# Decoder layer: self-attention, sixteen-head cross-attention and gated mixture of eight experts

A Trainium2 kernel in raw Bass, and a series of changes to it. Each change is traced through the code, then its result is given.

The kernel takes the batch in chunks of `NB` = 4 sequences of 128 tokens, and each `body(c, ...)` after the first interleaves the attention of chunk `c` with the 32 expert steps of chunk `c - 1`. The Tensor engine does products and transposes into eight PSUM banks, the Scalar and Vector engines evacuate and normalise, the Pool engine does masking, powers and expert sums, and the sync queue moves data. Several SBUF names share bytes: `x3T` is `cT`, `x3n` is `OT`, and `w_stage` covers the first eight of the nine slices of `work`, which later hold `h_full`, `Gb`, `yt`, `yacc` and one half of `x2`. Each engine runs its own instruction stream. The order between them comes only from semaphore waits; after the setup, most of their counts grow with the chunk, block, unit or expert step.

## The inputs

The reference program's inputs, by name, type and shape:

~~~text
x: float32 [32, 128, 128]
ctx_1024: float32 [32, 128, 128]
L0_attn_W_query: float32 [128, 128]
L0_attn_W_key: float32 [128, 128]
L0_attn_W_value: float32 [128, 128]
L0_xattn_w_q: float32 [128, 128]
L0_xattn_b_q: float32 [128]
L0_xattn_w_k: float32 [128, 128]
L0_xattn_b_k: float32 [128]
L0_xattn_w_v: float32 [128, 128]
L0_xattn_b_v: float32 [128]
L0_xattn_w_o: float32 [128, 128]
L0_xattn_b_o: float32 [128]
L0_ffn_gate_w: float32 [8, 128]
L0_ffn_w1: float32 [8, 128, 512]
L0_ffn_b1: float32 [8, 512]
L0_ffn_w2: float32 [8, 512, 128]
L0_ffn_b2: float32 [8, 128]
~~~

## The kernel

This version passes the check below. Parts that the changes do not touch are left out, as marked.

~~~python
from contextlib import ExitStack
import concourse.bass as bass
from concourse import mybir
F32 = mybir.dt.float32
F32R = mybir.dt.float32r
BF16 = mybir.dt.bfloat16
U32 = mybir.dt.uint32
ALU = mybir.AluOpType
ACT = mybir.ActivationFunctionType
AX_X = mybir.AxisListType.X
P = 128
NB = 4
TOK = NB * P
HEADS = 16
DH = P // HEADS
GROUPS = 4
HPG = HEADS // GROUPS
UNITS = NB * GROUPS
EXPERTS = 8
KF = 4
STEPS = EXPERTS * KF
RING = 3
LAG = 2
AHEAD = 5
MASKED = -1e30
EPS = 1e-5
SECOND_BANK = (1, 3)
W_STEPS = tuple(range(5, 13)) + tuple(range(20, 28))
NORM_UNIT = 5
A_STEPS = 15
def wait(eng, sem, value):
    if not isinstance(value, int) or value > 0:
        eng.wait_ge(sem, value)
def before(p, n, ring):
    return STEPS * p + max(n - ring + 1, 0)
def decoder_layer(nc, x, ctx_in, Wq_s, Wk_s, Wv_s, w_q, b_q, w_k, b_k, w_v, b_v, w_o, b_o,
                  gate_w, w1, b1, w2, b2, out):
    B = x.shape[0]
    CHUNKS = B // NB
    SCALE_S = float(P) ** -0.5
    SCALE_X = float(DH) ** -0.5
    x_v = x.rearrange("(c b) p d -> c p b d", b=NB)
    ctx_v = ctx_in.rearrange("(c b) p d -> c p b d", b=NB)
    out_v = out.rearrange("(c b) p d -> c p b d", b=NB)
    with ExitStack() as stack:
        def sb(name, shape, dt=F32):
            return stack.enter_context(nc.sbuf_tensor(name, shape, dt))
        def sem(name):
            return stack.enter_context(nc.semaphore(name))
        identf = sb("identf", [P, P])
        identb = sb("identb", [P, P], BF16)
        maskb = sb("maskb", [P, P], BF16)
        head_rows = sb("head_rows", [P, HEADS], BF16)
        expert_rows = sb("expert_rows", [P, EXPERTS], F32R)
        q_hi_sel = sb("q_hi_sel", [P, GROUPS, P], F32R)
        q_lo_sel = sb("q_lo_sel", [P, GROUPS, P], F32R)
        k_hi_sel = sb("k_hi_sel", [P, GROUPS, P], F32R)
        k_lo_sel = sb("k_lo_sel", [P, GROUPS, P], F32R)
        minus_half = sb("minus_half", [P, NB])
        expert_no = sb("expert_no", [P, EXPERTS])
        Aqk = sb("Aqk", [P, P])
        wvs = sb("wvs", [P, P])
        wqx = sb("wqx", [P, P])
        wkx = sb("wkx", [P, P])
        wvx = sb("wvx", [P, P])
        wo = sb("wo", [P, P])
        gw = sb("gw", [P, EXPERTS])
        cols = sb("cols", [P, 64])
        bv = sb("bv", [P, P])
        bo = sb("bo", [P, P])
        w1_hi = sb("w1_hi", [P, EXPERTS, TOK], F32R)
        w1_lo = sb("w1_lo", [P, EXPERTS, TOK], F32R)
        w2_hi = sb("w2_hi", [P, EXPERTS, KF, P], F32R)
        w2_lo = sb("w2_lo", [P, EXPERTS, KF, P], F32R)
        B1, B2, GW, BQ, BK = 0, STEPS, STEPS + 8, STEPS + 16, STEPS + 17
        X = sb("X", [P, 2, NB, P])
        C = sb("C", [P, NB, P])
        xn = sb("xn", [P, NB, P])
        PTs = xn
        xnT = sb("xnT", [P, TOK])
        cT = sb("cT", [P, TOK])
        x3T = cT
        Vs = C
        PT = sb("PT", [P, 2, TOK])
        Ps, GT = PT[:, 0, :], PT[:, 1, :]
        V4 = sb("V4", [P, NB, P])
        qk_hi = sb("qk_hi", [P, TOK], F32R)
        qk_lo = sb("qk_lo", [P, TOK], F32R)
        Kst = sb("Kst", [P, GROUPS, TOK], F32R)
        Qst = sb("Qst", [P, GROUPS, TOK], F32R)
        Kbd = sb("Kbd", [P, 2, GROUPS, HPG, P], F32R)
        Qbd = sb("Qbd", [P, 2, GROUPS, HPG, P], F32R)
        Vpad = sb("Vpad", [P, 2, HEADS, P])
        smx = sb("smx", [P, NB])
        nmx = sb("nmx", [P, NB])
        sden = sb("sden", [P, NB])
        srden = sb("srden", [P, NB])
        mx = sb("mx", [P, 2, HEADS])
        mcol = sb("mcol", [P, P], BF16)
        mT = sb("mT", [P, 2, P], BF16)
        rden = sb("rden", [P, HEADS])
        On = sb("On", [P, P])
        OT = sb("OT", [P, P])
        x3n = OT
        st1 = sb("st1", [P, NB, 6])
        mv1 = sb("mv1", [P, NB, 2])
        ve1 = sb("ve1", [P, NB])
        rs1 = sb("rs1", [P, NB])
        st3 = sb("st3", [P, 6])
        mv3 = sb("mv3", [P, 2])
        ve3 = sb("ve3", [P, 1])
        rs3 = sb("rs3", [P, 1])
        x3_hi = sb("x3_hi", [P, 2, TOK], F32R)
        x3_lo = sb("x3_lo", [P, 2, TOK], F32R)
        h_hi = sb("h_hi", [P, RING, TOK], F32R)
        h_lo = sb("h_lo", [P, RING, TOK], F32R)
        work = sb("work", [P, 7 + 2, TOK])
        h_full, Gb, yt, yacc = work[:, 0:RING, :], work[:, 3:5, :], work[:, 5, :], work[:, 6, :]
        x2 = work[:, 7:9, :].rearrange("p a (b d) -> p a b d", b=NB)
        w_stage = work[:, 0:EXPERTS, :]
        lg = sb("lg", [P, NB, EXPERTS])
        ex = sb("ex", [P, NB, EXPERTS])
        top = sb("top", [P, NB, 8])
        topi = sb("topi", [P, NB, 8], U32)
        topf = sb("topf", [P, NB, 8])
        is1 = sb("is1", [P, NB, EXPERTS])
        is2 = sb("is2", [P, NB, EXPERTS])
        gden = sb("gden", [P, NB])
        grden = sb("grden", [P, NB])
        gate = sb("gate", [P, NB, EXPERTS])
        gcol = sb("gcol", [P, P + (NB - 1) * 2 * EXPERTS])
        gT = sb("gT", [P, TOK], F32R)
        def pb(name):
            return stack.enter_context(nc.psum_tensor(name, [P, TOK], F32))
        pS, pT0, pT1, pO, pG, pH0, pH1, pY = (pb(n) for n in ("pS", "pT0", "pT1", "pO", "pG", "pH0", "pH1", "pY"))
        pT = (pT0, pT1)
        pH = (pH0, pH1)
        pG_b = pG[:, 0:P // 2].bitcast(BF16)
        zeroed, selected, bd_zeroed, rows_in, wts_in, w1_in, w2_in = (
            sem(n) for n in ("zeroed", "selected", "bd_zeroed", "rows_in", "wts_in", "w1_in", "w2_in"))
        cast_done, setup_T, setup_cp, aqk_ps, aqk_ready, w_hi, w_lo, vpad_init, sel_step = (
            sem(n) for n in ("cast_done", "setup_T", "setup_cp", "aqk_ps", "aqk_ready", "w_hi", "w_lo", "vpad_init", "sel_step"))
        x_in, c_in, out_done = sem("x_in"), sem("c_in"), sem("out_done")
        kbd_in = (sem("kbd_in0"), sem("kbd_in1"))
        qbd_in = (sem("qbd_in0"), sem("qbd_in1"))
        (ln_stat, ln_agg, ln_ve, ln_rstd, xn_ready, xT_ps, cT_ps, g_ps, vs_ps, k_ps, vx_ps, ss_ps, st_kps,
         xnT_ready, cT_ready, gt_ready, vs_ready, khi_ready, klo_ready, vx_ready, smax_done, nmx_ready, p_ready,
         kst_a, kst_d, pt_ps, pts_ready, pvs_ps, srden_done, x1_done, x1b_ready, q_ps, qst_ps, qst_a, qst_d) = (
            sem(n) for n in (
                "ln_stat", "ln_agg", "ln_ve", "ln_rstd", "xn_ready", "xT_ps", "cT_ps", "g_ps", "vs_ps", "k_ps",
                "vx_ps", "ss_ps", "kst_ps", "xnT_ready", "cT_ready", "gt_ready", "vs_ready", "qkhi_ready",
                "qklo_ready", "vx_ready", "smax_done", "nmx_ready", "p_ready", "kst_a", "kst_d", "pt_ps",
                "pts_ready", "pvs_ps", "srden_done", "x1_done", "x1b_ready", "q_ps", "qst_ps", "qst_a", "qst_d"))
        kst_ps, qkhi_ready, qklo_ready = st_kps, khi_ready, klo_ready
        (s_ps, max_done, m_hi, mcol_ready, mT_ps, mT_ready, st_ps, exp_done, keep_done, vpad_ready, pv_ps,
         o_rec, on_ready, ot_ps, ot_ready, wo_ps, x2_done, st3_done, mv3_done, ve3_done, rs3_done, x3n_ready,
         x3T_ps, x3hi_ready, x3T_ready, x3_ready) = (
            sem(n) for n in (
                "s_ps", "max_done", "m_hi", "mcol_ready", "mT_ps", "mT_ready", "st_ps", "exp_done", "keep_done",
                "vpad_ready", "pv_ps", "o_rec", "on_ready", "ot_ps", "ot_ready", "wo_ps", "x2_done", "st3_done",
                "mv3_done", "ve3_done", "rs3_done", "x3n_ready", "x3T_ps", "x3hi_ready", "x3T_ready", "x3_ready"))
        (lg_ps, lg_copied, top_done, topi_done, ex_in_done, ex_done, topf_done, gate_step, gcol_ready, gT_ps,
         gT_ready, gb_ps, gb_ready, up_ps, relu_done, lo_ready, dn_ps, y_scaled, y_added, oT_ps, out_ready) = (
            sem(n) for n in (
                "lg_ps", "lg_copied", "top_done", "topi_done", "ex_in_done", "ex_done", "topf_done", "gate_step",
                "gcol_ready", "gT_ps", "gT_ready", "gb_ps", "gb_ready", "up_ps", "relu_done", "lo_ready", "dn_ps",
                "y_scaled", "y_added", "oT_ps", "out_ready"))
        block = stack.enter_context(nc.Block())
        def wait_apart(eng, sem, value):
            if not isinstance(value, int):
                value = eng.to_reg(value)
                eng.wait_ge(selected, 1)
            wait(eng, sem, value)
        def X_of(c):
            return X[:, bass.ds(c % 2, 1), :, :].rearrange("p a b d -> p (a b) d")
        def cols_of(t, b):
            return t[:, b * P:(b + 1) * P]
        def tiles(t):
            return t[:, :].rearrange("p (b n) -> p b n", b=NB)
        @block.sync
        def _(sp):
            sp.dma_start(X[:, 0, :, :], x_v[0]).then_inc(x_in, 16)
            wts = ((Gb[:, 0, 0:P], Wq_s), (Gb[:, 0, P:2 * P], Wk_s), (wvs[:, :], Wv_s), (wqx[:, :], w_q),
                   (wkx[:, :], w_k), (wvx[:, :], w_v), (wo[:, :], w_o), (bv[:, :], b_v.partition_broadcast(P)),
                   (bo[:, :], b_o.partition_broadcast(P)))
            for dst, src in wts:
                sp.dma_start(dst, src).then_inc(wts_in, 16)
            sp.wait_ge(zeroed, 1)
            small = Gb[:, 0, 2 * P:3 * P]
            rows = ((B1, b1.rearrange("e (k p) -> (e k) p", p=P)), (B2, b2), (GW, gate_w),
                    (BQ, b_q.rearrange("(a n) -> a n", a=1)), (BK, b_k.rearrange("(a n) -> a n", a=1)))
            for r, src in rows:
                sp.dma_start(small[r:r + src.shape[0], :], src).then_inc(rows_in, 16)
            sp.dma_start(C[:, :, :], ctx_v[0]).then_inc(c_in, 16)
            sp.wait_ge(cast_done, 1)
            sp.wait_ge(aqk_ps, 1)
            sp.dma_start(w_stage, w1.rearrange("e h f -> h e f")).then_inc(w1_in, 16)
            def spread(bd, st, slot, b, done):
                for j in range(HPG):
                    sp.dma_start(bd[32 * j:32 * j + 32, slot, :, j, :].bitcast(F32),
                                 st[32 * j:32 * j + 32, :, b * P:(b + 1) * P].bitcast(F32)).then_inc(done[slot], 16)
            def transfers(c, last, experts):
                if not last:
                    wait_apart(sp, x2_done, NB * c)
                    sp.dma_start(X_of(c + 1), x_v[bass.ds(c + 1, 1)].rearrange("a p b d -> p (a b) d")).then_inc(x_in, 16)
                if not experts:
                    sp.wait_ge(bd_zeroed, 1)
                wait_apart(sp, kst_a, 2 * c + 2)
                wait_apart(sp, kst_d, 2 * c + 2)
                wait_apart(sp, s_ps, UNITS * c)
                spread(Kbd, Kst, 0, 0, kbd_in)
                spread(Kbd, Kst, 1, 1, kbd_in)
                wait_apart(sp, pvs_ps, c + 1)
                if not last:
                    sp.dma_start(C[:, :, :], ctx_v[bass.ds(c + 1, 1)].rearrange("a p b d -> p (a b) d")).then_inc(c_in, 16)
                wait_apart(sp, qst_a, 2 * c + 2)
                wait_apart(sp, qst_d, 2 * c + 2)
                wait_apart(sp, st_ps, UNITS * c)
                spread(Qbd, Qst, 0, 0, qbd_in)
                spread(Qbd, Qst, 1, 1, qbd_in)
                if not experts:
                    sp.wait_ge(w_lo, EXPERTS)
                    sp.dma_start(w_stage.rearrange("p e (k n) -> p e k n", k=KF),
                                 w2.rearrange("e (k p) h -> p e k h", p=P)).then_inc(w2_in, 16)
                wait_apart(sp, s_ps, UNITS * c + 4)
                spread(Kbd, Kst, 0, 2, kbd_in)
                wait_apart(sp, s_ps, UNITS * c + 8)
# ... lines 228 to 234 left out
            def store(p):
                wait_apart(sp, out_ready, p + 1)
                src = x2[:, bass.ds((p + 1) % 2, 1), :, :].rearrange("p a b d -> p (a b) d")
                sp.dma_start(out_v[bass.ds(p, 1)].rearrange("a p b d -> p (a b) d"), src).then_inc(out_done, 16)
            transfers(0, False, False)
            transfers(1, False, True)
# ... lines 241 to 246 left out
        def _(pool):
            pool.memset(Gb[:, 0, 2 * P:3 * P], 0.0).then_inc(zeroed, 1)
            pool.memset(identf[:, :], 0.0)
            pool.memset(maskb[:, :], 0.0)
# ... lines 251 to 253 left out
            pool.memset(yacc[:, :], 0.0)
            pool.memset(V4[:, :, :], 0.0)
            pool.memset(minus_half[:, :], -0.5)
            for e in range(EXPERTS):
# ... lines 258 to 265 left out
            pick = ((PT[:, 0, :], slice(0, 2)), (PT[:, 1, :], slice(2, 4)),
                    (yacc[:, :], slice(0, 4, 2)),
                    (V4[:, :, :].rearrange("p b n -> p (b n)"), slice(1, 4, 2)))
            for t, copies in pick:
                v = t.rearrange("p (h i d) -> p h i d", h=HEADS, d=DH)[:, :, copies, :]
# ... lines 271 to 282 left out
            pool.wait_ge(sel_step, 5)
            pool.memset(smx[:, :], 0.0).then_inc(selected, 1)
            def power(ve, rs, n):
                return pool.tensor_tensor(rs, ve, minus_half[:, 0:n], ALU.pow)
            def fill_vpad(c, b):
                wait_apart(pool, pv_ps, UNITS * c + GROUPS * (b - 1))
                wait_apart(pool, vx_ready, c + 1)
                w = P + 2 * DH
                for half in range(2):
                    flat = Vpad[:, b % 2, 8 * half:8 * half + 8, :].rearrange("p h n -> p (h n)")
                    vals = V4[:, b, 64 * half:64 * half + 64].rearrange("p (h d) -> p h d", d=DH)
                    pool.tensor_copy(flat[:, 0:7 * w].rearrange("p (h n) -> p h n", n=w)[:, :, 0:DH], vals[:, 0:7, :])
                    ins = pool.tensor_copy(flat[:, 7 * w:7 * w + DH], vals[:, 7, :])
                ins.then_inc(vpad_ready, 1)
            def keep_causal(c, u):
                wait_apart(pool, exp_done, UNITS * c + u + 1)
                v = PT[:, u % 2, :].rearrange("p (h q) -> p h q", h=HPG)
                pool.affine_select(out=v, in_=v, compare_op=ALU.is_ge, fill=0.0, base=0,
                                   pattern=[[0, HPG], [1, P]], channel_multiplier=-1).then_inc(keep_done, 1)
            def expert_step(p, n):
                e, r = divmod(n - 6, KF)
                if r == 0 and 1 <= e < EXPERTS:
                    pool.wait_ge(y_scaled, EXPERTS * p + e + 1)
                    pool.tensor_tensor(yacc[:, :], yacc[:, :], yt[:, :], ALU.add).then_inc(y_added, 1)
                    pool.wait_ge(y_added, (EXPERTS - 1) * p + e)
            def third_power(c, b):
                pool.wait_ge(ve3_done, NB * c + b + 1)
                power(ve3[:, :], rs3[:, :], 1).then_inc(rs3_done, 1)
            def norm_power(i):
                pool.wait_ge(ln_ve, i)
                power(ve1[:, :], rs1[:, :], NB).then_inc(ln_rstd, 1)
            def body(c, last, experts):
                p = c - 1
                def step(n):
                    if experts:
                        expert_step(p, n)
# ... lines 319 to 331 left out
                for u in range(UNITS):
# ... lines 333 to 336 left out
                    if g == 2 and b >= 1:
                        third_power(c, b - 1)
                    if u == NORM_UNIT + 1 and not last:
                        norm_power(2 * c + 3)
                    step(A_STEPS + u)
# ... lines 342 to 347 left out
            pool.memset(Kbd[:, :, :, :, :].bitcast(F32), 0.0)
            pool.memset(Qbd[:, :, :, :, :].bitcast(F32), 0.0).then_inc(bd_zeroed, 1)
            body(0, False, False)
            body(1, False, True)
# ... lines 352 to 357 left out
        def _(act):
            def copy(dst, src):
                return act.activation(dst, src, ACT.Copy)
# ... lines 361 to 373 left out
            def gates_T(p):
                act.wait_ge(gT_ps, p + 1)
                wait(act, gb_ps, EXPERTS * p)
                copy(gT[:, :], pG[:, :]).then_inc(gT_ready, 1)
            def stack_evac(dst, ps, done, c):
                for g in (0, 2):
                    act.wait_ge(ps, GROUPS * c + g + 1)
                    copy(dst[:, g, :], pT0[:, :]).then_inc(done, 1)
                    yield
            def third_T(c, b):
                act.wait_ge(x3T_ps, NB * c + b + 1)
                wait(act, oT_ps, c - 1)
                copy(x3_hi[:, bass.ds(c % 2, 1), b * P:(b + 1) * P].rearrange("p a n -> p (a n)"),
                     pG[:, 0:P]).then_inc(x3hi_ready, 1)
            def first_T(c):
                act.wait_ge(xT_ps, 2 * c + 1)
                copy(xnT[:, :], pT0[:, :]).then_inc(xnT_ready, 1)
            def gates_exp(p):
                act.wait_ge(ex_in_done, p + 1)
                act.activation(ex[:, :, :], ex[:, :, :], ACT.Exp).then_inc(ex_done, 1)
            def weights_hi(n):
                e = n % EXPERTS
                act.wait_ge(w1_in if n < EXPERTS else w2_in, 16)
                dst = w1_hi[:, e] if n < EXPERTS else w2_hi[:, e].rearrange("p k n -> p (k n)")
                copy(dst, w_stage[:, e, :]).then_inc(w_hi, 1)
            def body(c, last, experts):
                p = c - 1
                def step(n):
                    if experts:
                        expert_step(p, n)
                    elif n in W_STEPS:
                        weights_hi(W_STEPS.index(n))
# ... lines 406 to 421 left out
                next(kst)
                if experts:
                    gates_T(p)
                step(2)
                next(kst)
                step(3)
                act.wait_ge(pt_ps, c + 1)
                copy(PTs[:, :, :].rearrange("p b n -> p (b n)"), pO[:, :]).then_inc(pts_ready, 1)
                for n in range(4, 9):
                    step(n)
                act.wait_ge(xT_ps, 2 * c + 2)
                copy(xnT[:, :], pO[:, :]).then_inc(xnT_ready, 1)
                step(9)
                act.wait_ge(q_ps, c + 1)
                act.wait_ge(kst_ps, GROUPS * (c + 1))
                act.activation(qk_hi[:, :], pT0[:, :], ACT.Identity, bias=cols[:, BQ:BQ + 1]).then_inc(qkhi_ready, 1)
                step(10)
                qst = stack_evac(Qst, qst_ps, qst_a, c)
                wait(act, s_ps, UNITS * c)
                next(qst)
                step(11)
                next(qst)
                step(12)
                step(13)
                step(14)
                def m_T(b):
                    act.wait_ge(mT_ps, NB * c + b + 1)
                    wait(act, st_ps, UNITS * c + GROUPS * (b - 1))
                    copy(mT[:, b % 2, :], pG_b).then_inc(mT_ready, 1)
                def o_T(b):
                    act.wait_ge(ot_ps, NB * c + b + 1)
                    wait(act, x3T_ps, NB * c + b)
                    copy(OT[:, :], pG[:, 0:P]).then_inc(ot_ready, 1)
                m_T(0)
                for u in range(UNITS):
                    b, g = divmod(u, GROUPS)
                    act.wait_ge(st_ps, UNITS * c + u + 1)
                    wait(act, pv_ps, UNITS * c + u - 1)
                    act.activation(PT[:, u % 2, :], pT[u % 2][:, :], ACT.Exp, scale=SCALE_X).then_inc(exp_done, 1)
                    if g == 0 and b >= 2:
                        third_T(c, b - 2)
                    if g == 1 and b >= 1:
                        o_T(b - 1)
                    if g == 3 and b + 1 < NB:
                        m_T(b + 1)
                    step(A_STEPS + u)
                third_T(c, NB - 2)
                step(31)
                o_T(NB - 1)
                if not last:
                    first_T(c + 1)
                third_T(c, NB - 1)
            act.wait_ge(cast_done, 1)
            first_T(0)
            body(0, False, False)
            body(1, False, True)
            with act.Fori(2, CHUNKS - 1) as c:
                body(c, False, True)
            body(CHUNKS - 1, True, True)
            gates_exp(CHUNKS - 1)
            gates_T(CHUNKS - 1)
            for n in range(STEPS):
                expert_step(CHUNKS - 1, n)
        @block.vector
        def _(dve):
            dve.wait_ge(selected, 1)
            dve.tensor_copy(identb[:, :], identf[:, :])
            for t, src in ((q_hi_sel, PT[:, 0, :]), (q_lo_sel, PT[:, 1, :]),
                           (k_hi_sel, yacc[:, :]),
                           (k_lo_sel, V4[:, :, :].rearrange("p b n -> p (b n)"))):
                dve.tensor_copy(t[:, :, :].rearrange("p g n -> p (g n)"), src)
            dve.tensor_copy(expert_rows[:, :], Gb[:, 1, 0:EXPERTS]).then_inc(cast_done, 1)
            def norm_stats(src, i):
                for b in range(NB):
                    ins = dve.bn_stats(st1[:, b, :], src[:, b, :])
                ins.then_inc(ln_stat, 1)
                wait_apart(dve, ln_stat, i)
                for b in range(NB):
                    ins = dve.bn_aggr(mv1[:, b, :], st1[:, b, :])
                ins.then_inc(ln_agg, 1)
                dve.wait_ge(ln_agg, i)
                dve.tensor_scalar(ve1[:, :], mv1[:, :, 1], EPS, None, ALU.add).then_inc(ln_ve, 1)
            def norm_apply(src, i):
                dve.wait_ge(ln_rstd, i)
                for b in range(NB):
                    ins = dve.tensor_scalar(xn[:, b, :], src[:, b, :], mv1[:, b, 0:1], rs1[:, b:b + 1],
                                            ALU.subtract, ALU.mult)
                ins.then_inc(xn_ready, 1)
# ... lines 510 to 515 left out
            norm_apply(X_of(0), 1)
            dve.wait_ge(aqk_ps, 1)
            dve.tensor_copy(Aqk[:, :], pH1[:, 0:P]).then_inc(aqk_ready, 1)
            def weights_lo(n):
                e = n % EXPERTS
                hi, lo = (w1_hi[:, e], w1_lo[:, e]) if n < EXPERTS else (
                    t[:, e].rearrange("p k n -> p (k n)") for t in (w2_hi, w2_lo))
                dve.wait_ge(w_hi, n + 1)
                dve.tensor_tensor(lo, w_stage[:, e, :], hi.bitcast(F32), ALU.subtract).then_inc(w_lo, 1)
            def vpad_constants():
                dve.memset(Vpad[:, :, :, :], 0.0).then_inc(setup_cp, 1)
                dve.wait_ge(setup_cp, 2)
                for s in range(2):
                    for h in range(HEADS):
                        c0 = 2 * DH * (h % 8) + DH
                        ins = dve.memset(Vpad[:, s, h, c0:c0 + DH], 1.0)
                ins.then_inc(vpad_init, 1)
            def expert_scale(p, e):
                dve.wait_ge(dn_ps, STEPS * p + KF * (e + 1))
                dve.wait_ge(gb_ready, EXPERTS * p + e + 1)
                if e == 0:
                    wait(dve, oT_ps, p)
                else:
                    wait(dve, y_added, (EXPERTS - 1) * p + e - 1)
                dve.scalar_tensor_tensor(out=(yacc if e == 0 else yt)[:, :], in0=pY[:, :],
                                         scalar=cols[:, B2 + e:B2 + e + 1], in1=Gb[:, e % 2, :],
                                         op0=ALU.add, op1=ALU.mult).then_inc(y_scaled, 1)
            def expert_step(p, n):
                e, r = divmod(n - LAG - KF + 1, KF)
                if r == 0 and e >= 0:
                    expert_scale(p, e)
                if n < STEPS:
                    dve.wait_ge(relu_done, STEPS * p + n + 1)
                    wait(dve, dn_ps, before(p, n, RING))
                    dve.tensor_tensor(h_lo[:, n % RING, :], h_full[:, n % RING, :], h_hi[:, n % RING, :].bitcast(F32),
                                      ALU.subtract).then_inc(lo_ready, 1)
            def out_add(p):
                dve.wait_ge(oT_ps, p + 1)
                v = x2[:, bass.ds((p + 1) % 2, 1), :, :].rearrange("p a b d -> p (a b d)")
                dve.tensor_tensor(v, pG[:, :], v, ALU.add).then_inc(out_ready, 1)
            def third_x2(c, b):
                v = x2[:, bass.ds((c + 1) % 2, 1), b, :].rearrange("p a d -> p (a d)")
                dve.wait_ge(wo_ps, NB * c + b + 1)
                dve.wait_ge(x1b_ready, c + 1)
                if b == 0:
                    wait(dve, out_done, 16 * (c - 1))
                dve.tensor_tensor(v, pG[:, 0:P], X_of(c)[:, b, :], ALU.add).then_inc(x2_done, 1)
                wait_apart(dve, x2_done, NB * c + b + 1)
                dve.bn_stats(st3[:, :], v).then_inc(st3_done, 1)
                wait_apart(dve, st3_done, NB * c + b + 1)
                dve.bn_aggr(mv3[:, :], st3[:, :]).then_inc(mv3_done, 1)
                dve.wait_ge(mv3_done, NB * c + b + 1)
                dve.tensor_scalar(ve3[:, :], mv3[:, 1:2], EPS, None, ALU.add).then_inc(ve3_done, 1)
            def third_norm(c, b):
                dve.wait_ge(rs3_done, NB * c + b + 1)
                wait(dve, x3T_ps, NB * c + b)
                v = x2[:, bass.ds((c + 1) % 2, 1), b, :].rearrange("p a d -> p (a d)")
                dve.tensor_scalar(x3n[:, :], v, mv3[:, 0:1], rs3[:, :], ALU.subtract, ALU.mult).then_inc(x3n_ready, 1)
            def third_T(c, b):
                dve.wait_ge(x3T_ps, NB * c + b + 1)
                dve.wait_ge(x3hi_ready, NB * c + b + 1)
                dve.tensor_copy(x3T[:, b * P:(b + 1) * P], pG[:, 0:P]).then_inc(x3T_ready, 1)
                dve.wait_ge(x3T_ready, NB * c + b + 1)
                hi, lo = (t[:, bass.ds(c % 2, 1), b * P:(b + 1) * P].rearrange("p a n -> p (a n)") for t in (x3_hi, x3_lo))
                dve.tensor_tensor(lo, x3T[:, b * P:(b + 1) * P], hi.bitcast(F32), ALU.subtract).then_inc(x3_ready, 1)
            def gates_softmax(c):
                wait_apart(dve, lg_copied, c + 1)
                for b in range(NB):
                    ins = dve.max(top[:, b, :], lg[:, b, :])
                ins.then_inc(top_done, 1)
                dve.wait_ge(top_done, c + 1)
                dve.tensor_tensor(ex[:, :, :], lg[:, :, :], top[:, :, 0:1].to_broadcast([P, NB, EXPERTS]),
                                  ALU.subtract).then_inc(ex_in_done, 1)
# ... lines 589 to 594 left out
                dve.wait_ge(topf_done, c + 1)
                number = expert_no[:, :].unsqueeze(1).to_broadcast([P, NB, EXPERTS])
                dve.tensor_tensor(is1[:, :, :], number, topf[:, :, 0:1].to_broadcast([P, NB, EXPERTS]), ALU.is_equal)
                dve.tensor_tensor(is2[:, :, :], number, topf[:, :, 1:2].to_broadcast([P, NB, EXPERTS]),
                                  ALU.is_equal).then_inc(gate_step, 1)
                dve.wait_ge(gate_step, 5 * c + 1)
                dve.tensor_tensor(is1[:, :, :], is1[:, :, :], is2[:, :, :], ALU.add)
                dve.wait_ge(ex_done, c + 1)
                dve.tensor_reduce(gden[:, :], ex[:, :, :], AX_X, ALU.add).then_inc(gate_step, 1)
                dve.wait_ge(gate_step, 5 * c + 2)
                dve.reciprocal(grden[:, :], gden[:, :])
                dve.tensor_tensor(is1[:, :, :], is1[:, :, :], ex[:, :, :], ALU.mult).then_inc(gate_step, 1)
                dve.wait_ge(gate_step, 5 * c + 3)
                dve.tensor_tensor(gate[:, :, :], is1[:, :, :], grden[:, :].unsqueeze(2).to_broadcast([P, NB, EXPERTS]),
                                  ALU.mult).then_inc(gate_step, 1)
                dve.wait_ge(gate_step, 5 * c + 4)
                both = gcol[:, 0:2 * EXPERTS * NB].rearrange("p (b n) -> p b n", b=NB)
                hi = both[:, :, 0:EXPERTS]
                wait(dve, gT_ps, c)
                dve.tensor_copy(hi.bitcast(F32R), gate[:, :, :]).then_inc(gate_step, 1)
                dve.wait_ge(gate_step, 5 * c + 5)
                dve.tensor_tensor(both[:, :, EXPERTS:2 * EXPERTS], gate[:, :, :], hi, ALU.subtract).then_inc(gcol_ready, 1)
            def body(c, last, experts):
                p = c - 1
                def step(n):
                    if experts:
                        expert_step(p, n)
                    elif n in W_STEPS:
                        weights_lo(W_STEPS.index(n))
                dve.wait_ge(cT_ps, c + 1)
                wait(dve, lg_ps, c)
                wait(dve, x3_ready, NB * c)
                dve.tensor_copy(cT[:, :], pT1[:, :]).then_inc(cT_ready, 1)
                dve.wait_ge(vs_ps, c + 1)
                dve.tensor_copy(Vs[:, :, :].rearrange("p b n -> p (b n)"), pO[:, :]).then_inc(vs_ready, 1)
                def low(ps, bias, i):
                    dve.wait_ge(ps, c + 1)
                    dve.wait_ge(qkhi_ready, i)
                    dve.scalar_tensor_tensor(out=qk_lo[:, :], in0=pT0[:, :], scalar=cols[:, bias:bias + 1],
                                             in1=qk_hi[:, :].bitcast(F32), op0=ALU.add,
                                             op1=ALU.subtract).then_inc(qklo_ready, 1)
                low(k_ps, BK, 2 * c + 1)
                dve.wait_ge(vx_ps, c + 1)
                wait(dve, vpad_ready, NB * c)
                dve.tensor_tensor(V4[:, :, :], tiles(pT1), bv[:, :].unsqueeze(1).to_broadcast([P, NB, P]),
                                  ALU.add).then_inc(vx_ready, 1)
                if experts:
                    gates_softmax(p)
                step(0)
                dve.wait_ge(ss_ps, c + 1)
                dve.tensor_reduce(smx[:, :], tiles(pS), AX_X, ALU.max).then_inc(smax_done, 1)
                dve.wait_ge(smax_done, c + 1)
                dve.tensor_scalar(nmx[:, :], smx[:, :], -SCALE_S, None, ALU.mult).then_inc(nmx_ready, 1)
                if experts:
                    gates_top(p)
                step(1)
                def stack(dst, ps, done, g):
                    dve.wait_ge(ps, GROUPS * c + g + 1)
                    dve.tensor_copy(dst[:, g, :], pT1[:, :]).then_inc(done, 1)
                wait(dve, st_ps, UNITS * c)
                stack(Kst, kst_ps, kst_d, 1)
                step(2)
                stack(Kst, kst_ps, kst_d, 3)
# ... lines 658 to 696 left out
                def normalise(b):
                    i = NB * c + b + 1
                    heads = pO[:, 0:2 * P].rearrange("p (h n) -> p h n", h=HEADS)
                    dve.wait_ge(pv_ps, UNITS * c + GROUPS * (b + 1))
                    dve.reciprocal(rden[:, :], heads[:, :, DH]).then_inc(o_rec, 1)
                    dve.wait_ge(o_rec, i)
                    wait(dve, ot_ps, i - 1)
                    dve.tensor_tensor(On[:, :].rearrange("p (h d) -> p h d", h=HEADS), heads[:, :, 0:DH],
                                      rden[:, :].unsqueeze(2).to_broadcast([P, HEADS, DH]),
                                      ALU.mult).then_inc(on_ready, 1)
# ... lines 707 to 714 left out
                for u in range(UNITS):
# ... lines 716 to 725 left out
                    if g == 0 and b >= 1:
                        normalise(b - 1)
                    if u == NORM_UNIT and not last:
                        wait_apart(dve, x_in, 16 * (c + 2))
                        norm_stats(X_of(c + 1), 2 * c + 3)
                    if u == NORM_UNIT + 1 and not last:
                        norm_apply(X_of(c + 1), 2 * c + 3)
                third_T(c, NB - 2)
# ... lines 734 to 755 left out
        def _(pe):
            last_G = [None, None]
            def take_G(reader, count):
                if last_G[0] is not None:
                    wait(pe, *last_G)
                last_G[0], last_G[1] = reader, count
            def up(p, n):
                e, k = divmod(n, KF)
                if n == 0:
                    pe.wait_ge(x3_ready, NB * (p + 1))
                wait(pe, relu_done, before(p, n, 2))
                rh, rl = (t[:, bass.ds(p % 2, 1), :].rearrange("p a n -> p (a n)") for t in (x3_hi, x3_lo))
                wh, wl = w1_hi[:, e, k * P:(k + 1) * P], w1_lo[:, e, k * P:(k + 1) * P]
                pe.matmul(pH[n % 2][:, :], wh, rh, start=True, stop=False)
                pe.matmul(pH[n % 2][:, :], wh, rl, start=False, stop=False)
                pe.matmul(pH[n % 2][:, :], wl, rh, start=False, stop=True).then_inc(up_ps, 1)
            def down(p, n):
                e, k = divmod(n, KF)
                pe.wait_ge(lo_ready, STEPS * p + n + 1)
                if k == 0:
                    wait(pe, y_scaled, EXPERTS * p + e)
                rh, rl = h_hi[:, n % RING, :], h_lo[:, n % RING, :]
                wh, wl = w2_hi[:, e, k, :], w2_lo[:, e, k, :]
                pe.matmul(pY[:, :], wh, rh, start=(k == 0), stop=False)
                pe.matmul(pY[:, :], wl, rh, start=False, stop=False)
                pe.matmul(pY[:, :], wh, rl, start=False, stop=(k == KF - 1)).then_inc(dn_ps, 1)
            def expert_step(p, n):
                if n < STEPS:
                    up(p, n)
                if LAG <= n < STEPS + LAG:
                    down(p, n - LAG)
                if n % KF == 3 and n < STEPS:
                    e = n // KF
                    pe.wait_ge(gT_ready, p + 1)
                    take_G(gb_ready, EXPERTS * p + e + 1)
                    pe.matmul(pG[:, :], expert_rows[:, e:e + 1].to_broadcast([P, P]), gT[:, :],
                              start=True, stop=True).then_inc(gb_ps, 1)
            def transposes(bank, src, done):
                for b in range(NB):
                    mm = pe.transpose(cols_of(bank, b), src(b), identf[:, :])
                mm.then_inc(done, 1)
            def products(bank, lhsT, rhs, done):
                for b in range(NB):
                    mm = pe.matmul(cols_of(bank, b), lhsT(b), rhs(b), start=True, stop=True)
                mm.then_inc(done, 1)
            def gates_T(p):
                pe.wait_ge(gcol_ready, p + 1)
                take_G(gT_ready, p + 1)
                transposes(pG, lambda b: gcol[:, 2 * EXPERTS * b:2 * EXPERTS * b + P], gT_ps)
            def out_T(p):
                pe.wait_ge(y_added, (EXPERTS - 1) * (p + 1))
                take_G(out_ready, p + 1)
                transposes(pG, lambda b: cols_of(yacc, b), oT_ps)
            def first_T(c):
                pe.wait_ge(xn_ready, 2 * c + 1)
                wait(pe, exp_done, UNITS * c)
                transposes(pT0, lambda b: xn[:, b, :], xT_ps)
                pe.wait_ge(c_in, 16 * (c + 1))
                transposes(pT1, lambda b: C[:, b, :], cT_ps)
            def body(c, last, experts):
                p = c - 1
                def step(n):
                    if experts:
                        expert_step(p, n)
# ... lines 820 to 824 left out
                pe.wait_ge(cT_ready, c + 1)
                pe.matmul(pT0[:, :], wkx[:, :], cT[:, :], start=True, stop=True).then_inc(k_ps, 1)
                products(pT1, lambda b: cols_of(cT, b), lambda b: wvx[:, :], vx_ps)
                step(0)
                pe.wait_ge(gt_ready, c + 1)
                products(pS, lambda b: cols_of(xnT, b), lambda b: cols_of(GT, b), ss_ps)
                step(1)
                def stack(hi_sel, lo_sel, g, done):
                    bank = pT[g % 2]
                    pe.matmul(bank[:, :], hi_sel[:, g, :], qk_hi[:, :], start=True, stop=False)
                    pe.matmul(bank[:, :], lo_sel[:, g, :], qk_lo[:, :], start=False, stop=True).then_inc(done, 1)
# ... lines 836 to 885 left out
                def maxima_T(b):
                    pe.wait_ge(mcol_ready, NB * c + b + 1)
                    take_G(mT_ready, NB * c + b + 1)
                    pe.transpose(pG_b, mcol[:, :], identb[:, :]).then_inc(mT_ps, 1)
# ... lines 890 to 917 left out
                def o_T(b):
                    pe.wait_ge(on_ready, NB * c + b + 1)
                    take_G(ot_ready, NB * c + b + 1)
                    pe.transpose(pG[:, 0:P], On[:, :], identf[:, :]).then_inc(ot_ps, 1)
                def project(b):
                    take_G(x2_done, NB * c + b + 1)
                    pe.matmul(pG[:, 0:P], OT[:, :], wo[:, :], start=True, stop=True).then_inc(wo_ps, 1)
                def third_T(b):
                    pe.wait_ge(x3n_ready, NB * c + b + 1)
                    take_G(x3T_ready, NB * c + b + 1)
                    pe.transpose(pG[:, 0:P], x3n[:, :], identf[:, :]).then_inc(x3T_ps, 1)
                scores(0)
                step(12)
# ... lines 931 to 967 left out
                for b in range(NB):
                    mm = pe.matmul(pG[:, b * EXPERTS:(b + 1) * EXPERTS], cols_of(x3T, b), gw[:, :],
                                   start=True, stop=True)
                mm.then_inc(lg_ps, 1)
            pe.wait_ge(selected, 1)
            pe.wait_ge(wts_in, 16 * 9)
            pe.wait_ge(rows_in, 16 * 5)
            for i in range(3):
                mm = pe.transpose(cols_of(pH0, i), Gb[:, 0, i * P:(i + 1) * P], identf[:, :])
            mm.then_inc(setup_T, 1)
            pe.wait_ge(setup_cp, 1)
            pe.matmul(pH1[:, 0:P], Gb[:, 1, P:2 * P], Gb[:, 1, 2 * P:3 * P], start=True,
                      stop=True).then_inc(aqk_ps, 1)
            pe.wait_ge(cast_done, 1)
            first_T(0)
            pe.wait_ge(aqk_ready, 1)
# ... lines 984 to 995 left out
_INS = ['x', 'ctx_1024', 'L0_attn_W_query', 'L0_attn_W_key', 'L0_attn_W_value', 'L0_xattn_w_q', 'L0_xattn_b_q',
        'L0_xattn_w_k', 'L0_xattn_b_k', 'L0_xattn_w_v', 'L0_xattn_b_v', 'L0_xattn_w_o', 'L0_xattn_b_o',
        'L0_ffn_gate_w', 'L0_ffn_w1', 'L0_ffn_b1', 'L0_ffn_w2', 'L0_ffn_b2']
def kernel(**inputs):
# ... lines 1000 to 1005 left out
    for name in _INS:
        a = _np.ascontiguousarray(inputs[name])
        arrays[f"in_{name}_dram"] = a
        args.append(nc.dram_tensor(f"in_{name}_dram", a.shape, _mybir.dt.from_np(a.dtype), kind="ExternalInput").ap())
    out = nc.dram_tensor("out_0_dram", inputs['x'].shape, _mybir.dt.float32, kind="ExternalOutput").ap()
# ... lines 1011 to 1014 left out
~~~

## The check

Each version is built for the chip and then run in the instruction-level simulator with its race detector on. The run must end, and the outputs must be finite and agree with the reference within bounds. A version can fail by a data race (a PSUM bank conflict among them), a semaphore race, a deadlock, NaN or inf, wrong values, a read of memory that it has not written, or a refusal by the build. The simulator fills memory that was never written with NaN and refuses most reads of bytes that still belong to an earlier tile.

## Change 1, to the kernel above

~~~diff
--- before.py
+++ after.py
@@ -450,7 +450,7 @@
                     copy(mT[:, b % 2, :], pG_b).then_inc(mT_ready, 1)
                 def o_T(b):
                     act.wait_ge(ot_ps, NB * c + b + 1)
-                    wait(act, x3T_ps, NB * c + b)
+                    wait(act, wo_ps, NB * c + b)
                     copy(OT[:, :], pG[:, 0:P]).then_inc(ot_ready, 1)
                 m_T(0)
                 for u in range(UNITS):
~~~

The change makes the Scalar engine's `o_T(b)` wait on `wo_ps` instead of `x3T_ps`, at the same count, before it writes `OT`. Two things are to be checked: whether `project(b - 1)` raises `wo_ps` without needing anything that follows `o_T(b)`, and whether the Tensor engine's read of `x3n`, which shares the bytes of `OT`, is complete before each copy into `OT`.

`project(b - 1)` multiplies `OT` by `wo` and raises `wo_ps` to `NB * c + b`. Its operand is the copy made by `o_T(b - 1)`, so it needs nothing of `o_T(b)`. The Scalar queue reaches `o_T(1)` at unit 9 and `o_T(2)` at unit 13, one unit after `third_T(c, 0)` and `third_T(c, 1)`. After the loop, `third_T(c, NB - 2)` stands before `o_T(NB - 1)`. Each of these calls waits for `x3T_ps` at `NB * c + b`. That count needs `third_norm(c, b - 1)`, which depends on `third_x2(c, b - 1)` and its wait for the same `wo_ps` count. The new wait is therefore already satisfied on arrival.

The Tensor engine's transpose of `x3n` for block `b - 1` is what raises `x3T_ps` to `NB * c + b`. For `b = 0` the preceding body ends with `third_T(c, b)` for block 3, whose wait is 4 times the new `c`; in chunk 0 no earlier block exists. The PSUM page of the Trainium skill calls the Scalar queue strict FIFO, so those waits hold back the copy into `OT`. Both old readers are finished, and no byte is overwritten early.

Verdict: it passes the check.

Result: the version passed the check.

## Change 2, to the kernel above

~~~diff
--- before.py
+++ after.py
@@ -623,7 +623,6 @@
                         weights_lo(W_STEPS.index(n))
                 dve.wait_ge(cT_ps, c + 1)
                 wait(dve, lg_ps, c)
-                wait(dve, x3_ready, NB * c)
                 dve.tensor_copy(cT[:, :], pT1[:, :]).then_inc(cT_ready, 1)
                 dve.wait_ge(vs_ps, c + 1)
                 dve.tensor_copy(Vs[:, :, :].rearrange("p b n -> p (b n)"), pO[:, :]).then_inc(vs_ready, 1)
~~~

The change removes the Vector engine's wait on `x3_ready` before the copy of `pT1` into `cT`, whose bytes `x3T` shares. Two things are to be checked: whether the last subtraction in the Vector engine's `third_T` has read `x3T` before that copy writes, and whether the remaining wait on `lg_ps` covers the Tensor engine's reads of `x3T`.

In the Vector engine's `third_T(c, b)` a copy fills block `b` of `x3T` and raises `x3T_ready`; a subtraction then reads that block and raises `x3_ready`. For chunk 0 the fourth call subtracts over columns 384 to 511. In `body(1, ...)` the copy into `cT` writes columns 0 to 511 after waiting for `cT_ps` at 2 and `lg_ps` at 1. `first_T(1)` raises `cT_ps` after waits on `xn_ready`, `exp_done` and `c_in`, none of which the subtraction raises. The Tensor engine's printed wait on `x3_ready` is in `up`, reached through `step(0)`, after `pe.wait_ge(cT_ready, c + 1)`, so it comes too late to order the copy.

`lg_ps` is raised by the last of four matmuls that read `x3T`. Matmuls complete in program order, so the Tensor engine's reads are covered. These matmuls need the copied blocks, and the subtraction produces nothing for them.

Sharing a queue does not close the gap: the Trainium skill's VectorE page says the flush between operations is no data-visibility fence. The write to `cT` races with the subtraction's read of block 3.

Verdict: it fails with a data race.

Result: the version failed with a data race.

~~~text
RaceCondition: Single-core race (core 0)
WRITE(cT) without proper synchronization with prior op READ(cT) which is DVE instruction #174, but this WRITE is only synchronized with DVE instructions through #173.
Prior Instruction I-2612 : DVE TensorTensor wait:S[x3T_ready]>=4 out=[dt.float32r@x3_lo_set+384:[[1024, 128], [1, 128]]] in=[dt.float32@cT_set+384:[[512, 128], [1, 128]], dt.float32@x3_hi_set+384:[[1024, 128], [1, 128]]] op=AluOpType.subtract  update:S[x3_ready]++1
Current Instruction I-2617 : DVE TensorCopy wait:S[lg_ps]>=1 out=[dt.float32@cT_set:[[512, 128], [1, 512]]] in=[dt.float32@pT1_set:[[512, 128], [1, 512]]]  update:S[cT_ready]++1
~~~

## Change 3, to the kernel above

~~~diff
--- before.py
+++ after.py
@@ -192,8 +192,6 @@
             for r, src in rows:
                 sp.dma_start(small[r:r + src.shape[0], :], src).then_inc(rows_in, 16)
             sp.dma_start(C[:, :, :], ctx_v[0]).then_inc(c_in, 16)
-            sp.wait_ge(cast_done, 1)
-            sp.wait_ge(aqk_ps, 1)
             sp.dma_start(w_stage, w1.rearrange("e h f -> h e f")).then_inc(w1_in, 16)
             def spread(bd, st, slot, b, done):
                 for j in range(HPG):
~~~

The change removes the sync queue's waits on `cast_done` and `aqk_ps` before the load of `w1` into `w_stage`. Two things are to be checked: whether the Tensor engine's setup reads of `Gb` are complete before that load writes the same bytes of `work`, and whether the Vector engine's casts from `yacc` and `Gb` are complete before it as well.

The Tensor engine transposes `Gb[:, 0, ...]` and multiplies two blocks of `Gb[:, 1, ...]` only after `selected`, `wts_in` at 144 and `rows_in` at 80. `Gb` is `work[:, 3:5, :]`, inside `w_stage`, which is `work[:, 0:EXPERTS, :]`. On the sync queue the only wait left before the `w1` load is `sp.wait_ge(zeroed, 1)`. Nothing holds the load behind these reads, nor behind the weight loads into `Gb[:, 0, ...]`.

The Vector engine's casts read `yacc`, which is `work[:, 6, :]`, and `Gb[:, 1, 0:EXPERTS]`. They also wait for `selected`, which the Pool raises late in its setup. `zeroed` sits on the Pool's very first memset, so its later writes, such as `pool.memset(yacc[:, :], 0.0)`, are not covered. The columns `Gb[:, 1, 0:EXPERTS]` reach the Vector engine through `selected` alone, so they too are Pool setup data written after `zeroed`.

The reads are held behind `selected`, which follows the Pool's own setup writes to `work`, so those writes are exposed to the load before the reads are. Either write may land last, which is a data race.

Verdict: it fails with a data race.

Result: the version failed with a data race.

~~~text
RaceCondition: Single-core race (core 0)
WRITE(work) without proper synchronization with prior op WRITE(work) which is Pool instruction #9, but this WRITE is only synchronized with Pool instructions through #5. The current op is SDMA packets on HWDGE queue of SP (qSPDynamicHW) engines 0,1,2,3,4,5,6,7,8,9,10,11,12,13,14,15 (#16 on engine 0).
Prior Instruction I-328 :  PL Memset out=[dt.float32@work_set+2048:[[4608, 128], [1, 8]]] mode=Const constant=0 
Current Instruction I-69 :  SP DMACopy out=[dt.float32@work_set:[[4608, 128], [512, 8], [1, 512]]] in=[dt.float32@in_L0_ffn_w1_dram_set:[[512, 128], [65536, 8], [1, 512]]] queue=qSPDynamicHW mode=Copy oob_is_err=True cce_op=AluOpType.bypass single_packet=False ant_dge_precooked=True  update:S[w1_in]+=16
~~~
